# A change to a kernel

A Trainium2 kernel in raw Bass. Each change is traced through the code before it is run; then its result is given, and at the end why.

## The inputs

The reference program's inputs, by name, type and shape:

~~~text
x: float32 [2048, 512]
adj: float32 [2048, 2048]
L0_gnn_adj_scaling_factor: float32 []
L0_gnn_weight: float32 [512, 512]
L0_gnn_wgt_alpha: float32 []
L0_gnn_act_alpha: float32 []
L0_gnn_act_alpha2: float32 []
L1_gnn_W1: float32 [512, 64]
L1_gnn_W2: float32 [64, 64]
L1_gnn_W3: float32 [512, 64]
L1_gnn_U1_0: float32 [512, 512]
L1_gnn_U1_1: float32 [512, 512]
L1_gnn_U2_0: float32 [512, 512]
L1_gnn_U2_1: float32 [512, 512]
L1_gnn_gamma: float32 [512]
L1_gnn_beta: float32 [512]
~~~

## The kernel

This version passes the check below. Parts that the changes do not touch are left out, as marked.

~~~python
import numpy as np
import concourse.bass as bass
from concourse import mybir
from contextlib import ExitStack
F32, F16, I32 = mybir.dt.float32, mybir.dt.float16, mybir.dt.int32
ALU, ACT, AX = mybir.AluOpType, mybir.ActivationFunctionType, mybir.AxisListType
P = 128
N, D, DA = 2048, 512, 64
T = N // P
KC = D // P
G = 4
NG = T // G
CH = 512
NC = N // CH
ROUND = 12582912.0
EPS = 1e-5
SX, SW, SA, SV = 2.0 ** 10, 2.0 ** 8, 2.0 ** 10, 2.0 ** 8
# ... lines 18 to 42 left out
RUN = 4
# ... lines 44 to 61 left out
class Chain:
    def __init__(self, eng, sem, base=0):
        self.eng, self.sem, self.base, self.n = eng, sem, base, 0
    def __call__(self, ins, behind=0):
        self.n += 1
        ins.then_inc(self.sem, 1)
        self.eng.wait_ge(self.sem, self.base + self.n - behind)
    def free(self, ins):
        self.n += 1
        ins.then_inc(self.sem, 1)
def build(nc, x, adjT, scal, w, W1T, W2, W3, U10, U11, U20, U21, gamma, beta, out):
    ctx = ExitStack()
    with ctx:
        def sb(name, shape, dt):
            return ctx.enter_context(nc.sbuf_tensor(name, shape, dt))
        def bank(name):
            return ctx.enter_context(nc.psum_tensor(name, [P, CH], F32))
        def sem(name):
            return ctx.enter_context(nc.semaphore(name))
# ... lines 81 to 89 left out
        XR = sb("XR", [P, T, 2, D], F16)
        VR = sb("VR", [P, T, 2, D], F16)
        x_all = XR[:, :, :, :].rearrange("p t h d -> p t (h d)").bitcast(F32)
        E = sb("E", [P, 2 * G, N], F32)
# ... lines 94 to 96 left out
        turns = sb("turns", [P, 2, 2, T, P], F16)
        AT, ET = turns[:, 0, :, :, :], turns[:, 1, :, :, :]
        EC = ET.rearrange("p h t c -> p (h t) c").rearrange("p (k h b) c -> p k h b c", k=NC, h=2)
        WS = sb("WS", [P, N], F32)
        UW = sb("UW", [P, KC, 2, D], F16)
        UV = sb("UV", [P, KC, 2, D], F16)
        AH = sb("AH", [P, T, P], F16)
        WPK = sb("WPK", [P, KC, 2, P], F16)
        order = sb("order", [P, N], F16)[:, :]
        XF = sb("XF", [P, D], F32)
        XHL = sb("XHL", [P, 2, D], F16)
        XT = sb("XT", [P, 2, KC, P], F16)
        PKf = sb("PKf", [P, P], F32)
        WF = sb("WF", [P, D], F32)
        UO = sb("UO", [P, D], F32)
        RT = sb("RT", [P, D], F32)
        VHL = sb("VHL", [P, 2, D], F16)
        AD = sb("AD", [P, D], F32)
        ident = sb("ident", [P, P], F16)
        ident32 = sb("ident32", [P, P], F32)
        minus = sb("minus", [P, P], F16)
        diag = sb("diag", [P, 2, 2, P], F16)
        id_sw = sb("id_sw", [P, P], F16)
        sc = sb("sc", [P, 32], F32)
# ... lines 121 to 126 stand in the diff
        ls = sb("ls", [P, 2 * G, NC], F32)
        lq = sb("lq", [P, 2 * G, 2], F32)
        tot = sb("tot", [P, 2 * G], F32)
        nmx = sb("nmx", [P, 2 * G], F32)
        g4 = sb("g4", [P, 27, G], F32)
        squares = sb("squares", [P, N // 2], mybir.dt.bfloat16)
        w8 = sb("w8", [P, G, WIN], F32)
        cand = sb("cand", [P, G, 8 * PARTS], F32)
        win = sb("win", [P, G, 1 + WIDE], F32)
        run = sb("run", [P, G, 1 + WIDE], F32)
        gate = sb("gate", [P, G, 1 + WIDE], F32)
        ge = sb("ge", [P, G, 1 + WIDE], F32)
        h8 = sb("h8", [P, G, WIN], F32)
        flag = sb("flag", [P, 32], F32)
        fq = sb("fq", [P, 4], F32)
        frs = rstd
        ZT = Khl[:, 0, 0:2 * D].bitcast(F32)
        BATCHES = NG - 1
        fin_y = [E[:, b, :] for b in range(NG - 1)]
        fin_x = [u[:, :, :, :].rearrange("p k h d -> p (k h d)").bitcast(F32) for u in (UW, UV)] + [E[:, NG - 1, :]]
        fin_y, fin_x = ([u.rearrange("p (t d) -> p t d", t=G) for u in us] for us in (fin_y, fin_x))
        end_x = XR[:, 0:G, :, :].rearrange("p t h d -> p t (h d)").bitcast(F32)
        mean_w = PKf
        bet, X1B = XHL[:, :, :].rearrange("p h d -> p (h d)").bitcast(F32), WF
# ... lines 151 to 153 left out
        sup = E[:, 0:2, :].rearrange("p a n -> p (a n)").bitcast(F16).rearrange("p (t d) -> p t d", t=T)
        U10p = E[:, 2, :].bitcast(F16).rearrange("p (k h d) -> p k h d", k=KC, h=2)
        U11p = E[:, 3, :].bitcast(F16).rearrange("p (k h d) -> p k h d", k=KC, h=2)
        raw = E[:, 4:6, :]
        misc = E[:, 6, :].rearrange("p (a d) -> p a d", a=4)
        X1T, tmp, own = misc[:, 0, :], misc[:, 1, :], misc[:, 2, 2 * P:3 * P]
        key_sums = misc[:, 2, 0:2 * P].rearrange("p (h c) -> p h c", h=2)
        to_round = VR[:, :, :, :].rearrange("p t h d -> p t (h d)").bitcast(F32)
        xq = [ET[:, h, :, :].rearrange("p t c -> p (t c)").rearrange("p (t d) -> p t d", t=G) for h in range(2)]
        wq = E[:, 7, 0:N // 2].bitcast(F16).rearrange("p (k d) -> p k d", k=KC)
        w1t = E[0:DA, 7, N // 2:N // 2 + D]
        w2s = E[0:DA, 7, N // 2 + D:N // 2 + D + DA]
        w3s = misc[:, 3, 0:KC * DA].rearrange("p (k d) -> p k d", k=KC)
        w_raw = ET[:, :, :, :].rearrange("p h t c -> p (h t c)").bitcast(F32).rearrange("p (k d) -> p k d", k=KC)
        u_raw = WS[:, :].rearrange("p (k d) -> p k d", k=KC)
        u_parts = (U10p, U11p, UW, UV)
        at_hi = (AT[:, 0, :, :], AH[:, :, :])
        LB = [bank("LB0"), bank("LB1")]
        TB = [bank("TB0"), bank("TB1")]
        LOGITS = LB + TB
        AB, RB, XB, UB = bank("AB"), bank("RB"), bank("XB"), bank("UB")
        (s_const, s_ident, s_scal, s_win, s_uin, s_wsmall, s_gb, s_vmean, s_wstat, s_wvar, s_lnvar, s_quantw, s_wscale,
         s_uscaled, s_upart_h, s_upart_l, s_lnpow, s_xq, s_xqT, s_xqTc, s_mm1, s_mm1r, s_sup, s_w12, s_wpk) = [sem(n) for n in (
            "s_const", "s_ident", "s_scal", "s_win", "s_uin", "s_wsmall", "s_gb", "s_vmean", "s_wstat", "s_wvar", "s_lnvar",
            "s_quantw", "s_wscale", "s_uscaled", "s_upart_h", "s_upart_l", "s_lnpow", "s_xq", "s_xqT", "s_xqTc",
# ... lines 179 to 185 stand in the diff
            "s_raw", "s_ah", "s_al", "s_mm2", "s_atout", "s_x1", "s_x1b", "s_x1out", "s_var", "s_pow")]
        s_xf, s_xh, s_xl, s_xout, s_xT, s_xTh, s_xTs, s_xTc, s_u, s_ue, s_uout, s_v, s_ve, s_vh, s_vl, s_vout, \
            s_pk, s_pkc, s_pklo = [sem(n) for n in (
                "s_xf", "s_xh", "s_xl", "s_xout", "s_xT", "s_xTh", "s_xTs", "s_xTc", "s_u", "s_ue", "s_uout",
                "s_v", "s_ve", "s_vh", "s_vl", "s_vout", "s_pk", "s_pkc", "s_pklo")]
        s_lf, s_lc, s_sq, s_max, s_exp, s_any, s_kept, s_rden = [
            sem(n) for n in ("s_lf", "s_lc", "s_sq", "s_max", "s_exp", "s_any", "s_kept", "s_rden")]
        s_a = sem("s_a")
        s_et = [sem(f"s_et{c}") for c in range(NC)]
        s_atinh = [sem(f"s_atinh{h}") for h in range(2)]
        s_atinl, s_rh, s_adin, s_r, s_re, s_rsum, s_rout, s_xr, s_vr = [sem(n) for n in (
            "s_atinl", "s_rh", "s_adin", "s_r", "s_re", "s_rsum", "s_rout", "s_xr", "s_vr")]
        s_w, s_wf, s_wh, s_wl = [sem(n) for n in ("s_w", "s_wf", "s_wh", "s_wl")]
        s_zin, s_y, s_yout, s_fvar, s_frs, s_res, s_out = [sem(n) for n in (
            "s_zin", "s_y", "s_yout", "s_fvar", "s_frs", "s_res", "s_out")]
        s_finx, s_finy = ([sem(f"{n}{b}") for b in range(NG - 1)] for n in ("s_finx", "s_finy"))
        s_endx, s_end = sem("s_endx"), sem("s_end")
        s_xin = [sem(f"s_xin{b}") for b in range(NG)]
        c_dve, c_act = sem("c_dve"), sem("c_act")
        opened = [s_a, s_lc, s_sq, s_mm1, s_mm1r, s_y, s_yout, s_pkc, s_pklo, s_re, s_rout,
                  s_wf, s_ue, s_uout, s_ve, s_vl, s_vout, s_x1out, s_xl, s_xT, s_xqT, s_xqTc]
        block = ctx.enter_context(nc.Block())
        def weights_src(u):
            return u.rearrange("(k p) d -> p k d", p=P)
# ... lines 210 to 233 left out
        def bank_of(s, g, c):
            return (AB, RB)[(first_use(s, g) + c) % 2]
# ... lines 236 to 238 left out
        def _(sp):
            sp.dma_start(w_raw, weights_src(w)).then_inc(s_win, 16)
            sp.dma_start(sc[:, 0:4], scal.partition_broadcast(P)).then_inc(s_scal, 16)
            for b in range(NG):
                sp.dma_start(x_all[:, G * b:G * b + G, :], x[G * P * b:G * P * (b + 1)].rearrange("(t p) d -> p t d", p=P)
# ... lines 244 to 247 left out
            def u_in(n):
                if n:
                    sp.wait_ge(s_upart_h, n)
                    sp.wait_ge(s_upart_l, n)
                sp.dma_start(u_raw, weights_src((U10, U11, U20, U21)[n])).then_inc(s_uin, 16)
            u_in(0)
            sp.dma_start(bet, beta.partition_broadcast(P)).then_inc(s_gb, 16)
            sp.dma_start(raw[:, 0, :], adjT[0]).then_inc(s_raw, 16)
            u_in(1)
# ... lines 257 to 263 left out
                sp.wait_ge(s_ue, t + 1 + OPEN)
                sp.dma_start(xu10_d[t], UO[:, :]).then_inc(s_uout, 16)
            def adj_in(t):
                sp.wait_ge(s_raw, 16 * t)
                sp.wait_ge(s_ah, t - 1)
                sp.wait_ge(s_diag, t - 1)
                sp.dma_start(raw[:, t % 2, :], adjT[t]).then_inc(s_raw, 16)
            def at_out(t, h):
                sp.wait_ge(s_ah, t + 1)
                sp.wait_ge(s_al, t + 1)
                if t:
                    sp.wait_ge(s_atout, 16 * t)
                sp.dma_start(adj_parts[t], turns[:, h, :, :, :].rearrange("p h t c -> p h (t c)")
                             ).then_inc(s_atout, 16)
            def diag_out(t):
                sp.wait_ge(s_diag, t + 1)
                if t:
                    sp.wait_ge(s_diagout, 16 * t + 16)
                sp.dma_start(adj_parts[t, :, :, t * P:(t + 1) * P], diag[:, t % 2, :, :]).then_inc(s_diagout, 16)
            def l0_tile(t, odd):
                l0_stores(t)
                at_out(t + 1, odd)
                adj_in(t + 3)
# ... lines 287 to 295 stand in the diff
            diag_out(0)
            u_in(3)
            for t in range(1, T - 3):
                l0_tile(t, (t + 1) % 2)
            for t in range(T - 3, T - 1):
                l0_stores(t)
                at_out(t + 1, (t + 1) % 2)
                diag_out(t)
                post0_stores(t - 1)
            sp.wait_ge(s_mm2, T - 1)
            sp.wait_ge(s_atout, 16 * T)
            sp.wait_ge(s_diagout, 16 * T)
            sp.dma_start(at_hi[0].rearrange("p t c -> p (t c)"), adj_parts[0, :, 0]).then_inc(s_atinh[0], 16)
            sp.dma_start(at_hi[1].rearrange("p t c -> p (t c)"), adj_parts[1, :, 0]).then_inc(s_atinh[1], 16)
            l0_stores(T - 1)
            post0_stores(T - 2)
            post0_stores(T - 1)
            diag_out(T - 1)
            def at_hi_in(rs, t, odd):
                sp.wait_ge(s_rh, t - 1 + rs * T)
                sp.dma_start(at_hi[odd].rearrange("p t c -> p (t c)"), adj_parts[t, :, 0]).then_inc(s_atinh[odd], 16)
            def at_lo_in(rs, t):
                sp.wait_ge(s_r, t + rs * T)
# ... lines 319 to 460 left out
        def _(pool):
# ... lines 462 to 467 left out
            q.memset(ident32[:, :], 0.0).then_inc(s_ident, 1)
            q.memset(minus[:, :], 0.0).then_inc(s_ident, 1)
            pool.wait_ge(s_ident, 4)
            for m, v in ((ident, 1.0), (id_sw, SW), (ident32, 1.0), (minus, -1.0)):
                q.affine_select(out=m[:, :], in_=m[:, :], compare_op=ALU.not_equal, fill=v, base=0,
                                pattern=[[-1, P]], channel_multiplier=1).then_inc(s_ident, 1)
            q.memset(mean_w[:, :], 1.0 / P).then_inc(s_const, 1)
            q.memset(powc[:, 0, :], -0.5).then_inc(s_const, 1)
            q.memset(powc[:, 1, :], 0.5).then_inc(s_const, 1)
            q.memset(Plz[:, :], 0.0).then_inc(s_const, 1)
            pool.wait_ge(s_const, 3)
            pool.wait_ge(s_wvar, 1)
            q.tensor_tensor(sc[:, 11:12], sc[:, 10:11], powc[:, 0, 0:1], ALU.pow).then_inc(s_wscale, 1)
            q.memset(order[:, 0:1], 1.0).then_inc(s_order, 1)
            for k in range(LOG_N):
                pool.wait_ge(s_order, k + 1)
                q.tensor_scalar(order[:, 2 ** k:2 ** (k + 1)], order[:, 0:2 ** k], 2.0 ** k, None,
                                ALU.add).then_inc(s_order, 1)
            def ln_root(b):
                tiles = slice(G * b, G * b + G)
                pool.wait_ge(s_lnvar, b + 1)
                q.tensor_tensor(rstd[:, tiles], rstd[:, tiles], powc[:, 0, tiles], ALU.pow).then_inc(s_lnpow, 1)
            def u_lo(n):
                pool.wait_ge(s_upart_h, n + 1)
                q.tensor_tensor(u_parts[n][:, :, 1, :], u_raw, u_parts[n][:, :, 0, :],
                                ALU.subtract).then_inc(s_upart_l, 1)
            u_lo(0)
            for b in range(NG):
                ln_root(b)
            pool.wait_ge(s_sup, NG)
            u_lo(1)
            def x_lo(n, halves):
                pool.wait_ge(s_xf, n + 1)
                pool.wait_ge(s_xh, n + 1)
                q.tensor_tensor(halves[:, 1, :], XF[:, :], halves[:, 0, :], ALU.subtract).then_inc(s_xl, 1)
            def pk_lo(n, s, t, before, count):
                i = bass.ts(t, P)
                pool.wait_ge(s_pkc, n + 1 + OPEN)
                pool.wait_ge(before, count + OPEN)
                q.tensor_tensor(Plz[0:DA, i], PKf[0:DA, :], Phh[0:DA, i], ALU.subtract).then_inc(s_pklo, 1)
                pool.wait_ge(s_pklo, 2 * n + 1 + OPEN)
                q.tensor_tensor(Khl[DA:P, s, i], PKf[DA:P, :], Khl[DA:P, s, i], ALU.subtract).then_inc(s_pklo, 1)
                pool.wait_ge(s_pklo, 2 * n + 2 + OPEN)
            def v_lo(m, halves=VHL):
                pool.wait_ge(s_vh, m + 1)
                q.tensor_tensor(halves[:, 1, :], RT[:, :], halves[:, 0, :], ALU.subtract).then_inc(s_vl, 1)
            def of(halves, t):
                return halves[:, bass.ds(t, 1), :, :].rearrange("p o h d -> p (o h) d")
            def l0(t):
                pool.wait_ge(s_var, t + 1)
                q.tensor_tensor(sc[:, 14:15], sc[:, 13:14], powc[:, 0, 0:1], ALU.pow).then_inc(s_pow, 1)
            def x1_beta(t):
                pool.wait_ge(s_x1, t + 1)
                pool.wait_ge(s_x1out, 16 * t + OPEN)
                q.tensor_tensor(X1B[:, :], X1T, bet, ALU.add).then_inc(s_x1b, 1)
# ... lines 523 to 532 left out
            u_lo(2)
            l0_tile(1)
            u_lo(3)
# ... lines 536 to 551 left out
            def post(t, last=False):
# ... lines 553 to 556 left out
                q.tensor_tensor(XHL[:, 1, :], WF[:, :], XHL[:, 0, :], ALU.subtract).then_inc(s_wl, 1)
# ... lines 558 to 591 left out
        def _(pe):
# ... lines 593 to 596 left out
            mm(LB[0][:, 0:2], mean_w[:, :], sc[:, 5:7], start=True, stop=True).then_inc(s_wstat, 1)
# ... lines 598 to 602 left out
            banks = (AB, RB)
            def xq_transposed(b, i):
                t = b * G + i
                pe.wait_ge(s_xq, b + 1)
                pe.wait_ge(s_xqTc, max(t - 1, 0) + OPEN)
                for k in range(KC):
                    ins = tr(TB[i % 2][:, :].bitcast(F16)[:, k * P:(k + 1) * P], xq[b % 2][:, i, k * P:(k + 1) * P], ident[:, :])
                ins.then_inc(s_xqT, 1)
            def xq_product(b, i):
                t = b * G + i
                pe.wait_ge(s_xqTc, t + 1 + OPEN)
                pe.wait_ge(s_mm1r, max(t - 1, 0) + OPEN)
# ... lines 615 to 623 left out
            def adj_product_hi(t, h):
                pe.wait_ge(s_ah, t + 1)
                pe.wait_ge(s_x1, t)
                for j in range(T):
                    mm(AB[:, :], turns[:, h, 0, j, :], sup[:, j, :], start=(j == 0), stop=False)
            def adj_product_lo(t, h, n=None):
                pe.wait_ge(s_al, t + 1)
                for j in range(T):
                    if j == T // 4 and n is not None:
                        x_halves_turned(n)
                    mm(AB[:, :], turns[:, h, 1, j, :], sup[:, j, :], start=False, stop=(j == T - 1))
# ... lines 635 to 671 left out
            def post0(n):
# ... lines 673 to 676 left out
                three(RB[:, :], xh, xl, lambda k: U11p[:, k, 0, :], lambda k: U11p[:, k, 1, :]).then_inc(s_v, 1)
                pe.wait_ge(s_wpk, 4)
                pk_product(n, XB)
            def post0_last(n):
# ... lines 681 to 685 left out
                three(RB[:, :], xh, xl, lambda k: U11p[:, k, 0, :], lambda k: U11p[:, k, 1, :]).then_inc(s_v, 1)
            pe.wait_ge(s_sup, NG)
# ... lines 688 to 707 left out
            def logits(s, g):
# ... lines 709 to 711 left out
                if g == 0:
# ... lines 713 to 715 left out
                    for t in range(G):
                        for c in range(NC):
# ... lines 718 to 721 left out
                            r_products(0, r, r % 2, (AB, RB)[r % 2], n, n + 2)
# ... lines 723 to 756 left out
            def r_one(rs, t):
# ... lines 758 to 760 left out
                r_products(rs, t, t % 2, (AB, RB)[t % 2], R_HI if woven else 0, R_ALL)
            def r_span(rs, a, b):
                with pe.Fori(a, b, 2) as t:
                    if a != T - R_LATE + 1:
                        pe.wait_ge(s_re, t - 1 + rs * T + OPEN)
                    r_products(rs, t, 1, RB, 0, R_ALL)
                    pe.wait_ge(s_re, t + rs * T + OPEN)
                    r_products(rs, t + 1, 0, AB, 0, R_ALL)
# ... lines 769 to 856 left out
                x_turned(n)
                x_rest(n)
                pe.wait_ge(s_ue, n + OPEN)
                pe.wait_ge(s_pkc, n + OPEN)
                pe.wait_ge(s_xTc, n + 1)
                pk_product(n, UB)
                w_product(T - 1)
                pe.wait_ge(s_pkc, n + 1 + OPEN)
                u_product(T - 1)
            step_order(0, logits, nothing, r_one, r_span, group_start, pairs, last_post)
            step_order(1, logits, nothing, r_one, r_span, group_start, pairs, last_post)
        @block.scalar
        def _(act):
            a = nc.scalar.activation
            def u_hi(n):
                act.wait_ge(s_uin, 16 * (n + 1))
                a(u_raw, u_raw, ACT.Copy, scale=SW).then_inc(s_uscaled, 1)
                act.wait_ge(s_uscaled, n + 1)
                a(u_parts[n][:, :, 0, :], u_raw, ACT.Copy).then_inc(s_upart_h, 1)
            def xq_copied(t):
                act.wait_ge(s_xqT, t + 1 + OPEN)
                act.wait_ge(s_mm1, max(t - 1, 0) + OPEN)
                a(XT[:, t % 2, :, :].rearrange("p k c -> p (k c)"),
# ... lines 880 to 895 stand in the diff
                for i in range(1, G):
                    xq_copied(G * b + i)
# ... lines 898 to 906 stand in the diff
            def x_hi(t):
                act.wait_ge(s_xf, t + 1)
                a(XR[:, bass.ds(t, 1), 0, :].rearrange("p o d -> p (o d)"), XF[:, :], ACT.Copy).then_inc(s_xh, 1)
            def xT_halves(n):
                act.wait_ge(s_xT, n + 1 + OPEN)
                a(XT[:, :, :, :].rearrange("p h k c -> p (h k c)"), XB[:, :].bitcast(F16), ACT.Copy).then_inc(s_xTc, 1)
            def xT_hi(n):
                act.wait_ge(s_xT, n + 1 + OPEN)
                a(XT[:, 0, :, :].rearrange("p k c -> p (k c)"), XB[:, :], ACT.Copy).then_inc(s_xTh, 1)
            def xT_lo(n):
                act.wait_ge(s_xTs, n - T + 1)
                a(XT[:, 1, :, :].rearrange("p k c -> p (k c)"), XB[:, :], ACT.Copy).then_inc(s_xTc, 1)
            def pk(n, s, t, bank):
                i, scale = bass.ts(t, P), SV / (SX * SW)
                act.wait_ge(s_pk, n + 1)
                act.wait_ge(s_pklo, 2 * n + OPEN)
                a(PKf[:, :], bank[:, 0:P], ACT.Copy, scale=scale).then_inc(c_act, 1)
                a(Phh[0:DA, i], bank[0:DA, 0:P], ACT.Copy, scale=scale).then_inc(c_act, 1)
                a(Phh[DA:P, i], bank[0:DA, 0:P], ACT.Copy, scale=scale).then_inc(c_act, 1)
                a(Khl[0:DA, s, i], bank[DA:P, 0:P], ACT.Copy, scale=scale).then_inc(c_act, 1)
                a(Khl[DA:P, s, i], bank[DA:P, 0:P], ACT.Copy, scale=scale).then_inc(s_pkc, 1)
            def v_hi(t):
                a(VR[:, bass.ds(t, 1), 0, :].rearrange("p o d -> p (o d)"), RT[:, :], ACT.Copy).then_inc(s_vh, 1)
            def post0(t, last=False):
                if last:
                    pk(t, 0, t, XB)
                act.wait_ge(s_u, t + 1)
                act.wait_ge(s_uout, 16 * t + OPEN)
                a(UO[:, :], UB[:, :], ACT.Copy, scale=SV / (SX * SW)).then_inc(s_ue, 1)
                if not last:
                    x_hi(t + 1)
                act.wait_ge(s_v, t + 1)
                act.wait_ge(s_vl, t + OPEN)
                a(RT[:, :], RB[:, :], ACT.Copy, scale=SV / (SX * SW)).then_inc(s_ve, 1)
                act.wait_ge(s_ve, t + 1 + OPEN)
                v_hi(t)
                if not last:
                    pk(t, 0, t, XB)
            def l0_tile(t):
                turn_free(t + 1)
                adj_hi(t + 1)
                xT_halves(t - 1)
# ... lines 949 to 954 stand in the diff
            u_hi(3)
            with act.Fori(2, T - 1) as t:
                l0_tile(t)
            xT_halves(T - 2)
            post0(T - 2)
            xT_halves(T - 1)
            post0(T - 1, True)
            def logits_out(qq, slot, chunks=range(NC)):
                for c in chunks:
                    act.wait_ge(s_lf, NC * qq + c + 1)
                    a(E[:, slot, c * CH:(c + 1) * CH], LOGITS[c][:, :], ACT.Copy, scale=1.0 / (SV * SV),
                      accum_out=ls[:, bass.ds(slot, 1), c:c + 1].rearrange("p a b -> p (a b)")).then_inc(s_lc, 1)
            def squared(qq, slot):
                act.wait_ge(s_lc, NC * qq + NC + OPEN)
                for h in range(2):
                    act.wait_ge(s_sq, (squares_done(qq - T - 1) if qq > T else 0) + h + OPEN)
                    a(squares[:, :], E[:, slot, h * N // 2:(h + 1) * N // 2], ACT.Square,
                      accum_out=lq[:, bass.ds(slot, 1), h]).then_inc(s_sq, 1)
            def slot_free(qq):
                for c in range(NC):
                    act.wait_ge(s_et[c], 16 * qq + 16)
            def logits(s, g):
                gq = s * NG + g
# ... lines 978 to 987 left out
            def terms(s, g, tiles=range(G)):
                gq = s * NG + g
                for t in tiles:
# ... lines 991 to 996 left out
                    a(E[:, slot, :], E[:, slot, :], ACT.Exp, bias=nmx[:, slot:slot + 1],
                      accum_out=tot[:, slot:slot + 1]).then_inc(s_exp, 1)
            def r_half(rs, t, late=False):
                r = t + rs * T
                act.wait_ge(s_rsum, r + 1)
                if late:
                    act.wait_ge(s_u, 2 * T)
                    a(XR[:, bass.ds(t, 1), 0, :].rearrange("p o d -> p (o d)"), RT[:, :], ACT.Copy).then_inc(s_vh, 1)
                else:
                    act.wait_ge(s_vout, 16 * t + OPEN)
                    a(VHL[:, 0, :], RT[:, :], ACT.Copy).then_inc(s_vh, 1)
            def r_out(rs, t, bank, late=False, half=True):
# ... lines 1009 to 1015 left out
                a(RT[:, :], bank[:, :], ACT.Copy, scale=rinv[:, bass.ds(t, 1)]).then_inc(s_re, 1)
                if rs == 0 and half:
                    r_half(rs, t, late)
            def r_one(rs, t):
                r_out(rs, t, (AB, RB)[t % 2], t >= T - R_LATE)
            def r_span(rs, a, b):
                late = rs == 0 and a >= T - R_LATE
                with act.Fori(a, b, 2) as t:
                    r_out(rs, t, RB, late)
                    r_out(rs, t + 1, AB, late)
            def post_out(t):
# ... lines 1027 to 1029 left out
                a(UO[:, :], UB[:, :], ACT.Copy, scale=SV / (SX * SW)).then_inc(s_ue, 1)
            def w_out(t):
                act.wait_ge(s_w, t + 1)
                act.wait_ge(s_wl, t)
                a(WF[:, :], XB[:, :], ACT.Copy, scale=SV / (SX * SW)).then_inc(s_wf, 1)
                act.wait_ge(s_wf, t + 1 + OPEN)
                act.wait_ge(s_xout, 16 * t)
                a(XHL[:, 0, :], WF[:, :], ACT.Copy).then_inc(s_wh, 1)
            def a_out(s, g, t, slot, bank):
                act.wait_ge(s_a, NC * (t + s * T + 1) + OPEN)
                act.wait_ge(s_rden, s * NG + g + 1)
                if s == 0:
                    act.wait_ge(s_xl, T + OPEN)
                    act.wait_ge(s_xT, t + T + OPEN)
                    a(XF[:, :], bank[:, :], ACT.Copy, scale=rden[:, slot:slot + 1]).then_inc(s_xf, 1)
                else:
# ... lines 1046 to 1050 left out
                    a(y[:, :], bank[:, :], ACT.Copy, scale=rden[:, slot:slot + 1]).then_inc(s_ue, 1)
# ... lines 1052 to 1098 left out
                post_out(T - 1)
            step_order(0, logits, terms, r_one, r_span, group_start, pairs, last_post)
            step_order(1, logits, terms, r_one, r_span, group_start, pairs, last_post)
        @block.vector
        def _(dve):
            v = nc.vector
            ch = Chain(dve, c_dve)
            dve.wait_ge(s_win, 16)
            for k in range(KC):
                i = v.bn_stats(st6[:, k, :], w_raw[:, k, :])
            ch(i)
            ch(v.bn_aggr(sc[:, 16:18], st6[:, :, :].rearrange("p a b -> p (a b)")))
            ch(v.tensor_tensor(sc[:, 6:7], sc[:, 16:17], sc[:, 16:17], ALU.mult))
            ch(v.tensor_tensor(sc[:, 6:7], sc[:, 6:7], sc[:, 17:18], ALU.add))
            dve.wait_ge(s_scal, 16)
            v.tensor_copy(sc[:, 5:6], sc[:, 16:17]).then_inc(s_vmean, 1)
            dve.wait_ge(s_wstat, 1)
            NW = D * D
            ch(v.tensor_copy(sc[:, 7:9], LB[0][:, 0:2]))
            ch(v.tensor_tensor(sc[:, 9:10], sc[:, 7:8], sc[:, 7:8], ALU.mult))
            ch(v.tensor_tensor(sc[:, 9:10], sc[:, 8:9], sc[:, 9:10], ALU.subtract))
            v.tensor_scalar(sc[:, 10:11], sc[:, 9:10], NW / (NW - 1.0), None, ALU.mult).then_inc(s_wvar, 1)
            ch(v.reciprocal(sc[:, 18:22], sc[:, 0:4]))
            ch(v.tensor_scalar(sc[:, 22:23], sc[:, 2:3], 1.0 / 15, None, ALU.mult))
# ... lines 1123 to 1133 stand in the diff
                    (ch if i == G - 1 else ch.free)(v.bn_stats(st6[:, i, :], x_all[:, G * b + i, :]))
                for i in range(G):
# ... lines 1136 to 1170 stand in the diff
                ct(v.tensor_scalar(AD[:, KC * DA:2 * KC * DA], w3s.rearrange("p k d -> p (k d)"), SW, None, ALU.mult))
                for wi in range(2):
                    src = AD[:, wi * KC * DA:(wi + 1) * KC * DA].rearrange("p (k c) -> p k c", k=KC)
                    c = slice(wi * DA, (wi + 1) * DA)
                    v.tensor_copy(WPK[:, :, 0, c], src).then_inc(s_wpk, 1)
                    dve.wait_ge(s_wpk, 2 * wi + 1)
                    v.tensor_tensor(WPK[:, :, 1, c], src, WPK[:, :, 0, c], ALU.subtract).then_inc(s_wpk, 1)
            def adj_sums(t):
                dve.wait_ge(s_raw, 16 * t + 16)
                v.tensor_reduce(key_sums[:, t % 2, :], raw[:, t % 2, :].rearrange("p (j c) -> p c j", j=T), AX.X,
                                ALU.add).then_inc(s_part, 1)
            def adj_lo(t):
                dve.wait_ge(s_ah, t + 1)
# ... lines 1184 to 1200 stand in the diff
                ct(v.tensor_tensor(own, raw[:, t % 2, bass.ts(t, P)], ident32[:, :], ALU.add))
                dve.wait_ge(s_diagout, 16 * t)
# ... lines 1203 to 1208 stand in the diff
                    adj_sums(t + 1)
                    adj_lo(t + 1)
                if not last and not first:
                    own_block(t + 1, ct)
                dve.wait_ge(s_mm2, t + 1)
                dve.wait_ge(s_x1b, t)
                ct(v.tensor_scalar(sc[:, 25:26], LB[0][:, 0:1], 2.0, 1.0, ALU.mult, ALU.add))
                ct(v.tensor_scalar(sc[:, 25:26], sc[:, 25:26], 1e-12, SA, ALU.max, ALU.mult))
                v.scalar_tensor_tensor(X1T, AB[:, :], sc[:, 24:25], x_all[:, t, :], ALU.mult, ALU.add).then_inc(s_x1, 1)
                dve.wait_ge(s_x1, t + 1)
                ct(v.bn_stats(st6[:, 0, :], X1T))
                ct.free(v.reciprocal(rinv[:, bass.ds(t, 1)], sc[:, 25:26]))
                ct(v.bn_aggr(mv[:, 0, :], st6[:, 0, :]))
                v.tensor_scalar(sc[:, 13:14], mv[:, 0, 1:2], EPS, None, ALU.add).then_inc(s_var, 1)
                dve.wait_ge(s_pow, t + 1)
                dve.wait_ge(s_xl, t + OPEN)
                ct(v.tensor_scalar(tmp, X1T, mv[:, 0, 0:1], sc[:, 14:15], ALU.subtract, ALU.mult))
                v.tensor_scalar(XF[:, :], tmp, 0.0, SX, ALU.max, ALU.mult).then_inc(s_xf, 1)
                assert ct.n == per0 - (3 if last or first else 1)
# ... lines 1228 to 1236 stand in the diff
            with dve.Fori(1, T - 1) as t:
                layer0(t)
                v.tensor_copy(sc[:, 26:27], sc[:, 25:26]).then_inc(c_dve, 1)
            dve.wait_ge(c_dve, base + per0 * (T - 1))
            layer0(T - 1, True)
            base -= 3
            base += per0 * T
            def row(k):
                return g4[:, k, :]
            junk = [WS[:, :].bitcast(mybir.dt.bfloat16)[:, h * N:(h + 1) * N] for h in range(2)]
            def s_of(e, t, k, op):
                return v.scalar_tensor_tensor(junk[t % 2], e, g4[:, k, t:t + 1], e, op, ALU.mult,
                                              accum_out=g4[:, F_, t:t + 1])
            def bisect(e, t):
                c = slice(t, t + 1)
                lo, hi, u, f, tgt, a1, a2 = (g4[:, k, c] for k in (LO, HI, U, F_, TGT, A1, A2))
                v.memset(lo, E_LOW)
                v.memset(hi, E_TOP)
                v.drain()
                with dve.Fori(0, BISECT):
                    v.tensor_tensor(u, lo, hi, ALU.add)
                    v.drain()
                    v.tensor_scalar(u, u, 0.5, None, ALU.mult)
# ... lines 1260 to 1272 left out
            def rank_equals(e, t):
# ... lines 1274 to 1277 left out
                v.tensor_tensor(rest, g4[:, TGT, t:t + 1], g4[:, F_, t:t + 1], ALU.subtract)
# ... lines 1279 to 1297 left out
                free = [cnt[1 - k][:, h * (N // RUN):(h + 1) * (N // RUN)].unsqueeze(1) for h in range(2)]
                v.tensor_copy(free[0], runs[:, :, RUN - 1].unsqueeze(1))
                v.drain()
                before = free[running(free, 0, N // RUN)][:, 0, :N // RUN - 1]
# ... lines 1302 to 1326 left out
            def first_guess(g, gq, ct):
                tiles, sl = slots_of(g)
                def moments():
# ... lines 1330 to 1337 left out
                    ct(v.scalar_tensor_tensor(row(VAR), row(MSQ), 1.0 / N, row(A1), ALU.mult, ALU.subtract))
# ... lines 1339 to 1347 left out
                ct.free(v.tensor_scalar(row(LNU).bitcast(I32), row(A1), -PER_E / 2, UNIT, ALU.mult, ALU.add))
# ... lines 1349 to 1351 left out
            def few_left(ct):
                ct.free(v.scalar_tensor_tensor(row(CAPU), row(U), FEW, row(TGT), ALU.mult, ALU.is_ge))
# ... lines 1354 to 1357 left out
            def by_width(ct, aim, last):
                per_sig = TOP_P / (2 * PHI_P)
                ct(v.tensor_tensor(row(D_), row(F_), row(TGT), ALU.subtract))
                ct.free(v.tensor_copy(g4[:, UP:DP + 1, :], g4[:, U:D_ + 1, :]))
# ... lines 1362 to 1364 left out
                ct.free(v.scalar_tensor_tensor(row(X_), row(A1), per_sig, row(RS), ALU.mult, ALU.mult))
                ct(v.scalar_tensor_tensor(row(LOW), row(A1), 0.0, row(A2), ALU.min, ALU.mult))
                ct.free(v.tensor_scalar(row(LOW), row(LOW), -BELOW_BEND * TOP_P, 1.0, ALU.mult, ALU.add))
                if ABOVE_BEND[s]:
                    ct(v.scalar_tensor_tensor(row(DU), row(A1), 0.0, row(A2), ALU.max, ALU.mult))
                    ct.free(v.scalar_tensor_tensor(row(LOW), row(DU), -ABOVE_BEND[s] * TOP_P, row(LOW), ALU.mult,
# ... lines 1371 to 1382 left out
            def by_slope(ct, aim):
                per_sig = TOP_P / (2 * PHI_P)
                ct.free(v.tensor_tensor(row(SU), row(U), row(UP), ALU.add))
                ct.free(v.tensor_tensor(row(DU), row(U), row(UP), ALU.subtract))
                ct.free(v.tensor_tensor(row(X_), row(U), row(RS), ALU.mult))
                few_left(ct)
                ct(v.tensor_tensor(row(D_), row(F_), row(TGT), ALU.subtract))
                ct.free(v.tensor_tensor(row(DD), row(D_), row(DP), ALU.subtract))
                ct.free(v.scalar_tensor_tensor(row(A1), row(U), aim, row(D_), ALU.mult, ALU.add))
                ct(v.reciprocal(row(SU), row(SU)))
                ct.free(v.scalar_tensor_tensor(row(DD), row(DD), -1.0, row(DD), ALU.mult, ALU.max))
                ct(v.tensor_tensor(row(DU), row(DU), row(SU), ALU.mult))
                ct.free(v.scalar_tensor_tensor(row(DD), row(U), INERTIA, row(DD), ALU.mult, ALU.add))
                ct(v.scalar_tensor_tensor(row(DU), row(DU), -1.0, row(DU), ALU.mult, ALU.max))
                ct.free(v.reciprocal(row(DD), row(DD)))
# ... lines 1398 to 1408 left out
            def search(g, gq, ct):
                tiles, sl = slots_of(g)
                if s == 0:
# ... lines 1412 to 1415 left out
                    ct.free(v.tensor_tensor(row(LNU), row(LNU), row(MEAN), ALU.subtract))
# ... lines 1417 to 1420 left out
                for it in range(SEARCH_N - 1):
                    for slot, t in tiles:
                        if it == 0:
                            dve.wait_ge(s_exp, G * gq + t + 1)
                            if t == G - 1:
                                ct(v.tensor_scalar(row(TGT), tot[:, sl], TOP_P, None, ALU.mult))
                                ct.free(v.reciprocal(row(A2), row(TGT)))
                                ct(v.tensor_scalar(row(DLO), tot[:, sl], 1.0 - TOP_P, None, ALU.mult))
                                ct.free(v.tensor_tensor(row(RS), row(A2), row(SIG), ALU.mult))
# ... lines 1430 to 1434 left out
                for slot, t in tiles:
# ... lines 1436 to 1443 left out
            def halved(slot, ct):
# ... lines 1445 to 1447 left out
                v.scalar_tensor_tensor(lo, kept, SE, hi, ALU.mult, ALU.subtract).then_inc(s_kept, 1)
# ... lines 1449 to 1459 left out
            def settle(g, gq, ct):
                tiles, sl = slots_of(g)
                wide = [P, G, WIDE]
                below = win[:, :, 1:]
                ct.free(v.tensor_tensor(win[:, :, 0], row(DLO), row(F_), ALU.subtract))
                ct.free(v.tensor_reduce(row(FULL), cand[:, :, 7:8 * PARTS:8], AX.X, ALU.max))
# ... lines 1466 to 1472 left out
                dve.wait_ge(c_dve, ct.base + ct.n)
# ... lines 1474 to 1477 left out
                ct.free(v.tensor_tensor(row(FULL), row(FULL), win[:, :, WIDE], ALU.max))
                ct(v.tensor_reduce(row(THR), run[:, :, 1:], AX.X, ALU.max))
                ct.free(v.tensor_tensor(run[:, :, 1:], below, row(THR).unsqueeze(2).broadcast_to(wide), ALU.is_equal))
                ct(v.tensor_tensor(row(FULL), row(FULL), row(THR), ALU.is_ge))
                ct(v.tensor_tensor(run[:, :, 1:], run[:, :, 1:], ge[:, :, 0:WIDE], ALU.mult))
                ct.free(v.tensor_tensor(row(FULL), row(FULL), ge[:, :, 0], ALU.max))
# ... lines 1484 to 1486 left out
                ct.free(v.tensor_scalar(row(BAD), row(BAD), 1.0, None, ALU.add))
# ... lines 1488 to 1491 left out
                for k in range(1, 4):
                    i = v.tensor_copy(fq[0:32, k:k + 1], fq[32 * k:32 * k + 32, 0:1])
                    (ct if k == 3 else ct.free)(i)
                ct(v.tensor_reduce(turned[0:32, 0:1], fq[0:32, :], AX.X, ALU.max))
                v.transpose(total[0:32, :], turned[0:32, :]).then_inc(s_any, 1)
                ct.free(masked(tiles[0][0], 0, THR))
                first_kept = ct.base + ct.n
# ... lines 1499 to 1509 left out
                with dve.If(any_flag != NEVER):
                    v.drain()
                    for slot, t in tiles:
                        repaired(slot, t)
                    masked(tiles[0][0], 0, THR)
                    v.drain()
                dve.wait_ge(c_dve, first_kept)
                for slot, t in tiles:
# ... lines 1518 to 1521 left out
                    if t == G // 2 - 1 and g < NG - 1 and early(g + 1) < G:
                        largest(g + 1, gq + 1, ct, slice(early(g + 1), G))
# ... lines 1524 to 1527 left out
            start = base
            for s in range(2):
                SEARCH_N = SEARCH[s]
                for g in range(NG):
                    ct = Chain(dve, c_dve, start)
                    gq = g + s * NG
                    if s and g == 0:
                        v.memset(lq[:, 2:G, 1], 0.0).then_inc(s_sqd, 1)
                        for t in range(2, G):
                            largest(g, gq, ct, slice(0 if t == 2 else t, t + 1))
# ... lines 1538 to 1541 left out
                    elif g == 0:
                        largest(g, gq, ct, slice(0, G))
                    first_guess(g, gq, ct)
                    search(g, gq, ct)
                    if g < NG - 1:
                        largest(g + 1, gq + 1, ct, slice(0, early(g + 1)))
                    settle(g, gq, ct)
                    start += ct.n
            ch = Chain(dve, c_dve, start)
            def normed(tiles, nth):
                n = len(tiles)
                first = tiles[0][0]
                for k, (m, y, x1) in enumerate(tiles):
                    (ch if k == n - 1 else ch.free)(v.bn_stats(st6[:, k, :], y))
                for k, (m, y, x1) in enumerate(tiles):
                    (ch if k == n - 1 else ch.free)(v.bn_aggr(mv[:, m, :], st6[:, k, :]))
                v.tensor_scalar(frs[:, first:first + n], mv[:, first:first + n, 1], EPS * SV * SV, None,
                                ALU.add).then_inc(s_fvar, 1)
                for k, (m, y, x1) in enumerate(tiles):
                    (ch if k == n - 1 else ch.free)(v.scalar_tensor_tensor(y, y, mv[:, m, 0:1], gam[:, :], ALU.subtract,
                                                                           ALU.mult))
                dve.wait_ge(s_frs, nth)
                for k, (m, y, x1) in enumerate(tiles):
# ... lines 1565 to 1602 left out
~~~

## The check

Each version is built for the chip and then run in the instruction-level simulator with its race detector on. The run must end, and the outputs must be finite and agree with the reference within bounds. A version can fail by a data race, a semaphore race, a deadlock, NaN or inf, wrong values, a read of memory that it has not written, or a refusal by the build. The simulator fills memory that was never written with NaN and refuses most reads of bytes that still belong to an earlier tile.

## Change 1, to the kernel above

~~~diff
--- before.py
+++ after.py
@@ -121,6 +121,7 @@
         mv = sb("mv", [P, T, 2], F32)
         st6 = sb("st6", [P, 4, 6], F32)
         rstd = sb("rstd", [P, T], F32)
+        ln_scale = sb("ln_scale", [P, 2, T], F32)
         powc = sb("powc", [P, 2, T], F32)
         rinv = sb("rinv", [P, T], F32)
         rden = sb("rden", [P, 2 * G], F32)
@@ -179,7 +180,7 @@
             "s_mm1", "s_mm1r", "s_sup", "s_w12", "s_wpk")]
         s_part = sem("s_part")
         s_sqd = sem("s_sqd")
-        s_lifted = sem("s_lifted")
+        s_lnscale, s_relu = sem("s_lnscale"), sem("s_relu")
         s_diag, s_diagout = sem("s_diag"), sem("s_diagout")
         s_order = sem("s_order")
         s_raw, s_ah, s_al, s_mm2, s_atout, s_x1, s_x1b, s_x1out, s_var, s_pow = [sem(n) for n in (
@@ -287,9 +288,9 @@
                 diag_out(t)
                 post0_stores(t - 1)
             adj_in(1)
-            u_in(2)
             at_out(0, 0)
             adj_in(2)
+            u_in(2)
             l0_stores(0)
             at_out(1, 1)
             adj_in(3)
@@ -880,16 +881,19 @@
                   TB[t % 2][:, :].bitcast(F16)[:, 0:D], ACT.Copy).then_inc(s_xqTc, 1)
             def support_out(t):
                 act.wait_ge(s_mm1, t + 1 + OPEN)
-                a(to_round[:, t, :], (AB, RB)[t % 2][:, :], ACT.Copy, scale=sc[:, 22:23]).then_inc(s_mm1r, 1)
-            def support_rounded(b):
-                tiles = slice(G * b, G * b + G)
-                act.wait_ge(s_lifted, b + 1)
-                a(sup[:, tiles, :], to_round[:, tiles, :], ACT.Copy, bias=-ROUND).then_inc(s_sup, 1)
+                a(to_round[:, t, :], (AB, RB)[t % 2][:, :], ACT.Relu, scale=sc[:, 27:28]).then_inc(s_mm1r, 1)
+            def relu(b):
+                act.wait_ge(s_lnscale, b + 1)
+                for t in range(G * b, G * b + G):
+                    a(to_round[:, t, :], x_all[:, t, :], ACT.Relu, scale=ln_scale[:, 0, t:t + 1],
+                      bias=ln_scale[:, 1, t:t + 1]).then_inc(s_relu, 1)
             def adj_hi(t):
                 act.wait_ge(s_raw, 16 * t + 16)
                 a(turns[:, t % 2, 0, :, :].rearrange("p t c -> p (t c)"), raw[:, t % 2, :], ACT.Copy,
                   scale=SA).then_inc(s_ah, 1)
-            u_hi(0)
+            relu(0)
+            relu(1)
+            relu(2)
             adj_hi(0)
             for b in range(NG):
                 xq_copied(G * b)
@@ -898,9 +902,8 @@
                     support_out(G * b + i - 1)
                 support_out(G * b + G - 1)
                 if b == 0:
-                    u_hi(1)
-                else:
-                    support_rounded(b - 1)
+                    relu(3)
+                    u_hi(0)
             def turn_free(t):
                 act.wait_ge(s_mm2, t - 1)
                 act.wait_ge(s_atout, 16 * t - 16)
@@ -949,6 +952,7 @@
                 post0(t - 1)
             act.wait_ge(s_mm1, T + OPEN)
             adj_hi(1)
+            u_hi(1)
             u_hi(2)
             x_hi(0)
             l0_tile(1)
@@ -1123,11 +1127,19 @@
             ch(v.tensor_scalar(sc[:, 23:24], sc[:, 1:2], 1.0 / 7, None, ALU.mult))
             ch(v.tensor_scalar(sc[:, 24:25], sc[:, 3:4], 1.0 / (15 * SA), sc[:, 0:1], ALU.mult, ALU.mult))
             ch(v.tensor_tensor(sc[:, 24:25], sc[:, 24:25], sc[:, 18:19], ALU.mult))
+            ch(v.tensor_tensor(sc[:, 27:28], sc[:, 22:23], sc[:, 23:24], ALU.mult))
+            ch(v.tensor_scalar(sc[:, 27:28], sc[:, 27:28], sc[:, 21:22], 15.0, ALU.mult, ALU.mult))
             dve.wait_ge(s_wscale, 1)
             ch(v.tensor_scalar(w_raw, w_raw, sc[:, 7:8], sc[:, 11:12], ALU.subtract, ALU.mult))
             ch(v.tensor_scalar(w_raw, w_raw, sc[:, 19:20], 1.0, ALU.mult, ALU.min))
             ch(v.tensor_scalar(w_raw, w_raw, -1.0, 7.0, ALU.max, ALU.mult))
             v.tensor_scalar(wq, w_raw, ROUND, ROUND, ALU.add, ALU.subtract).then_inc(s_quantw, 1)
+            def x_scale(b):
+                tiles = slice(G * b, G * b + G)
+                dve.wait_ge(s_lnpow, b + 1)
+                ch(v.tensor_scalar(ln_scale[:, 0, tiles], rstd[:, tiles], sc[:, 20:21], 15.0, ALU.mult, ALU.mult))
+                v.scalar_tensor_tensor(ln_scale[:, 1, tiles], mv[:, tiles, 0], -1.0, ln_scale[:, 0, tiles], ALU.mult,
+                                       ALU.mult).then_inc(s_lnscale, 1)
             for b in range(NG):
                 dve.wait_ge(s_xin[b], 16)
                 for i in range(G):
@@ -1136,35 +1148,27 @@
                     (ch if i == G - 1 else ch.free)(v.bn_aggr(mv[:, G * b + i, :], st6[:, i, :]))
                 tiles = slice(G * b, G * b + G)
                 v.tensor_scalar(rstd[:, tiles], mv[:, tiles, 1], EPS, None, ALU.add).then_inc(s_lnvar, 1)
+                if b:
+                    x_scale(b - 1)
+            x_scale(NG - 1)
             ch(v.memset(gate[:, :, :], 1.0))
             ch.free(v.memset(gate[:, :, 0], 0.0))
             ch(v.memset(flag[:, :], 0.0))
             def quantise_x(b):
-                tiles = slice(G * b, G * b + G)
-                dve.wait_ge(s_lnpow, b + 1)
-                for i in range(G):
-                    t = G * b + i
-                    (ch if i == G - 1 else ch.free)(v.tensor_scalar(
-                        to_round[:, t, :], x_all[:, t, :], mv[:, t, 0:1], rstd[:, t:t + 1], ALU.subtract, ALU.mult))
-                u = to_round[:, tiles, :]
-                ch(v.tensor_scalar(u, u, 0.0, sc[:, 20:21], ALU.max, ALU.mult))
-                ch(v.tensor_scalar(u, u, 1.0, 15.0, ALU.min, ALU.mult))
+                u = to_round[:, G * b:G * b + G, :]
+                dve.wait_ge(s_relu, G * b + G)
+                ch(v.tensor_scalar(u, u, 15.0, ROUND, ALU.min, ALU.add))
                 if b >= 2:
                     dve.wait_ge(s_xqT, G * (b - 1) + OPEN)
                 else:
                     dve.wait_ge(s_quantw, 1)
-                v.tensor_scalar(xq[b % 2], u, ROUND, ROUND, ALU.add, ALU.subtract).then_inc(s_xq, 1)
+                v.tensor_scalar(xq[b % 2], u, ROUND, None, ALU.subtract).then_inc(s_xq, 1)
             def quantise_support(b):
                 tiles = slice(G * b, G * b + G)
                 dve.wait_ge(s_mm1r, G * (b + 1) + OPEN)
                 u = to_round[:, tiles, :]
-                ch(v.tensor_scalar(u, u, sc[:, 23:24], 0.0, ALU.mult, ALU.max))
-                ch(v.tensor_scalar(u, u, sc[:, 21:22], 15.0, ALU.mult, ALU.mult))
-                if b < NG - 1:
-                    v.tensor_scalar(u, u, 15.0, ROUND, ALU.min, ALU.add).then_inc(s_lifted, 1)
-                else:
-                    ch(v.tensor_scalar(u, u, 15.0, ROUND, ALU.min, ALU.add))
-                    v.tensor_scalar(sup[:, tiles, :], u, ROUND, None, ALU.subtract).then_inc(s_sup, 1)
+                ch(v.tensor_scalar(u, u, 15.0, ROUND, ALU.min, ALU.add))
+                v.tensor_scalar(sup[:, tiles, :], u, ROUND, None, ALU.subtract).then_inc(s_sup, 1)
             def wpk_parts(ct):
                 dve.wait_ge(s_w12, 1)
                 ct(v.tensor_scalar(AD[:, 0:KC * DA], LB[1][:, 0:KC * DA], SW, None, ALU.mult))
@@ -1184,17 +1188,6 @@
                 v.scalar_tensor_tensor(turns[:, t % 2, 1, :, :].rearrange("p t c -> p (t c)"), raw[:, t % 2, :], SA,
                                        turns[:, t % 2, 0, :, :].rearrange("p t c -> p (t c)"), ALU.mult,
                                        ALU.subtract).then_inc(s_al, 1)
-            quantise_x(0)
-            quantise_x(1)
-            quantise_x(2)
-            quantise_support(0)
-            quantise_x(3)
-            quantise_support(1)
-            quantise_support(2)
-            quantise_support(3)
-            adj_lo(0)
-            adj_sums(0)
-            base = ch.n
             per0 = 9
             def own_block(t, ct):
                 dve.wait_ge(s_diag, t)
@@ -1203,6 +1196,19 @@
                 ct(v.tensor_scalar(diag[:, t % 2, 0, :], own, SA, None, ALU.mult))
                 v.scalar_tensor_tensor(diag[:, t % 2, 1, :], own, SA, diag[:, t % 2, 0, :], ALU.mult,
                                        ALU.subtract).then_inc(s_diag, 1)
+            quantise_x(0)
+            quantise_x(1)
+            quantise_x(2)
+            adj_lo(0)
+            adj_sums(0)
+            own_block(0, ch)
+            quantise_support(0)
+            quantise_x(3)
+            wpk_parts(ch)
+            quantise_support(1)
+            quantise_support(2)
+            quantise_support(3)
+            base = ch.n
             def layer0(t, last=False, first=False):
                 ct = Chain(dve, c_dve, t * per0 + base)
                 if not last:
@@ -1228,9 +1234,7 @@
             base = ch.n
             layer0(0, first=True)
             ct = Chain(dve, c_dve, base + per0 - 3)
-            own_block(0, ct)
             own_block(1, ct)
-            wpk_parts(ct)
             base += ct.n - 2
             v.tensor_copy(sc[:, 26:27], sc[:, 25:26]).then_inc(c_dve, 1)
             dve.wait_ge(c_dve, base + per0)
~~~

### Trace

1. The diff, in order.
 - SBUF gains `ln_scale` `[P, 2, T]` F32, 128 bytes a partition.
 - Semaphore `s_lifted` goes; `s_lnscale` and `s_relu` come.
 - SP: `u_in(2)` moves from before `at_out(0, 0)` to after `adj_in(2)`.
 - ACT: `support_out` becomes Relu with scale `sc[:, 27:28]`. `support_rounded` goes, and `relu(b)` reads `x_all` and `ln_scale` and writes `to_round`.
 - ACT order: `u_hi(0)` at the head is replaced by `relu(0)`, `relu(1)`, `relu(2)`. After the first batch come `relu(3)` and `u_hi(0)`. `u_hi(1)` moves to after `adj_hi(1)`.
 - DVE: two ops write `sc[:, 27:28]`, and `x_scale(b)` is new. `quantise_x` and `quantise_support` are shorter.
 - DVE order: `adj_lo(0)`, `adj_sums(0)`, `own_block(0, ch)` and `wpk_parts(ch)` move earlier, and `base` is taken later.
 - The Pool block has no hunk.

2. Operands of the new ops. `ln_scale[:, 0, t:t+1]` and `[:, 1, t:t+1]` are [P, 1] fp32 in SBUF, used as scale and bias of an activation; the Trainium skill's page "ScalarE: Activation LUTs" says scale and bias may be per-partition pointer operands. `sc[:, 27:28]` is written by the first new tensor_tensor from columns 22 and 23, then by a tensor_scalar reading columns 27 and 21. Column 21 is in `v.reciprocal(sc[:, 18:22], sc[:, 0:4])`, and each op is followed by a chain wait. ACT first reads column 27 in `support_out(0)`, after `s_mm1`, which follows `s_xq`, an increment placed later on DVE than those chain waits. Legal and written.

3. Chain counts. Is the base still consistent? `layer0(0, first=True)` leaves its chain at per0 - 3 = 6. `ct = Chain(dve, c_dve, base + per0 - 3)` then takes `own_block(1, ct)`, with two `ct` calls (the add into `own` and the tensor_scalar into `diag`), so `ct.n` is 2 and `base += ct.n - 2` adds 0. The `tensor_copy` adds one: 6 + 2 + 1 = 9, and `dve.wait_ge(c_dve, base + per0)` waits for base + 9. The calls of `own_block(0, ch)` and `wpk_parts(ch)` are in `ch.n` before `base = ch.n`. The counts agree.

4. `x_scale(b)`: who supplies `rstd`? DVE writes var + EPS and increments `s_lnvar`; Pool's `ln_root(b)` waits `s_lnvar >= b + 1`, takes the power in place and increments `s_lnpow`; `x_scale` opens with `dve.wait_ge(s_lnpow, b + 1)`. Its first op is waited for by `ch`, the second increments `s_lnscale`. The data order is sound, provided that Pool gets to `ln_root`.

5. Does Pool get there? Its printed stream after the `order` loop is:
 - `u_lo(0)`, whose first line is `pool.wait_ge(s_upart_h, n + 1)`, so it waits for `s_upart_h >= 1`;
 - `for b in range(NG): ln_root(b)`, giving `s_lnpow` 1 to 4;
 - `pool.wait_ge(s_sup, NG)`, then `u_lo(1)`.
 These statements stand consecutively in the Pool body, and the diff touches none of them. `s_lnpow` therefore stays 0 until `s_upart_h` is 1.

6. Who increments `s_upart_h`? Only `u_hi(n)` on ACT in the printed lines: `a(u_parts[n][:, :, 0, :], u_raw, ACT.Copy).then_inc(s_upart_h, 1)`. Before the change `u_hi(0)` was the first ACT work and needed only `s_uin >= 16`, which SP's `u_in(0)` supplies without any wait of its own. After the change the ACT stream is `relu(0)`, `relu(1)`, `relu(2)`, `adj_hi(0)`, then batch 0 of the copies, `relu(3)`, and only then `u_hi(0)`.

7. Does `relu(0)` pass with `s_upart_h` at 0? It opens with `act.wait_ge(s_lnscale, b + 1)`, that is `s_lnscale >= 1`. The sole incrementer is `x_scale(0)` on DVE, called in the batch loop at b = 1. DVE takes batch 0 statistics (`s_lnvar` 1), batch 1 statistics (`s_lnvar` 2), then stands at `s_lnpow >= 1`. The cycle closes: ACT in `relu(0)` waits for DVE, DVE in `x_scale(0)` waits for Pool, Pool in `u_lo(0)` waits for ACT's `u_hi(0)`, which is behind `relu(0)` on ACT's own stream. Values at the standstill are `s_lnvar` = 2, `s_lnpow` = 0, `s_lnscale` = 0, `s_upart_h` = 0.

8. Can an engine slip past? Each wait is in its engine's instruction stream, and the skill's overview gives each engine one stream and its own program counter, synchronised only through semaphores. No `OPEN` credit applies: `s_lnpow`, `s_lnscale` and `s_upart_h` are not in `opened`. The printed ACT body from its start to `relu(0)` holds only definitions and no call of `u_hi`. The cycle does not depend on timing.

9. Does anything earlier fail first? DVE's own start needs `s_win`, `s_scal`, `s_wstat` and `s_wscale`. `s_wscale` comes from Pool before the `order` loop and thus before `u_lo(0)`, so that part runs. `s_quantw` and both statistics batches proceed as before. The only added accesses reached are the two writes of `sc[:, 27:28]`, on one engine with chain waits.

10. Later places, briefly. `quantise_x(b)` waits `s_relu >= 4(b + 1)`, matching four increments per `relu`. Dropping `support_rounded` leaves DVE as the single incrementer of `s_sup`, four times, meeting `s_sup >= NG`. `wpk_parts(ch)` now waits `s_w12` earlier; the PE lines that feed it are partly left out, so nothing rests on them. `u_in(2)` waits `s_upart_h >= 2`, with `u_hi(1)` after `adj_hi(1)`; `adj_in(1)` and `at_out(0, 0)` precede it on SP, which suits that order. None of this is reached.

11. Weighing. The three-engine cycle of steps 5 to 7 is certain on every schedule and lies at the opening of the run, before any `relu` output exists. The forecast is that ACT, DVE and Pool stop for ever, with PE and SP stuck behind them, and that the run does not end.

Verdict before the run: it deadlocks (chance of passing: 2 in 100).

### Result

The version deadlocked.

~~~text
DeadlockException: Deadlock detected!
simulate(): machine quiescent with 34 timeline(s) still parked — deadlock:
  core 0 I-1370: parked on SemWait { wait: SyncWait { sync_type: semaphore, id: 114, ant_name: Some("s_upart_h"), wait_mode: sem_ge_imm, wait_value: Some(1), wait_reg: None }, receive_overhead_ns: 35 }
  core 0 I-1917: parked on SemWait { wait: SyncWait { sync_type: semaphore, id: 117, ant_name: Some("s_xq"), wait_mode: sem_ge_imm, wait_value: Some(1), wait_reg: None }, receive_overhead_ns: 12 }
  core 0 I-65: parked on SemWait { wait: SyncWait { sync_type: semaphore, id: 114, ant_name: Some("s_upart_h"), wait_mode: sem_ge_imm, wait_value: Some(1), wait_reg: None }, receive_overhead_ns: 0 }
  core 0 I-7142: parked on SemWait { wait: SyncWait { sync_type: semaphore, id: 127, ant_name: Some("s_lnscale"), wait_mode: sem_ge_imm, wait_value: Some(1), wait_reg: None }, receive_overhead_ns: 8 }
[cut]
~~~

## Trying a fix

Steps 5 to 7 found this cycle. In the printed part, which is cut, I-7142 parked on `s_lnscale` >= 1 is ACT's `relu(0)`, and I-1370 or I-65, on `s_upart_h` >= 1, is Pool's `u_lo(0)`. Pool must run `ln_root` first; `u_hi(0)` can stay late.

~~~diff
--- before.py
+++ after.py
@@ -493,7 +493,7 @@
                 q.tensor_tensor(u_parts[n][:, :, 1, :], u_raw, u_parts[n][:, :, 0, :],
                                 ALU.subtract).then_inc(s_upart_l, 1)
-            u_lo(0)
             for b in range(NG):
                 ln_root(b)
+            u_lo(0)
             pool.wait_ge(s_sup, NG)
             u_lo(1)
~~~

The four `ln_root` calls need only `s_lnvar`, which DVE supplies, so `s_lnpow`, `s_lnscale` and `relu` follow; `u_hi(0)` then frees `u_lo(0)`. No count or space changes. `u_in(1)` waits longer on SP, yet raw tile 0 is already requested. The remaining risk is what the deadlock hid: the earlier `wpk_parts(ch)` and `own_block(0, ch)`, of which the `s_w12` ordering of the first rests partly on left-out PE lines. These are likely sound, so a pass is favoured. Chance of passing: 82 in 100.

The patched version passed the check.

The pass confirms the cycle and clears the doubt over the earlier `wpk_parts(ch)` and `own_block(0, ch)` within the check; the patched version was not run on a chip. The patch cures the fault and adds no needless order: `u_hi(0)` stands behind `relu(3)`, which waits `s_lnscale` >= 4, so all four `ln_root` calls had to precede `u_lo(0)` anyway. No part of the change is given up. What `wpk_parts(ch)` needs from PE rests partly on left-out lines, so for that order only the passing run speaks.

## Why change 1 failed

The rule is that a wait blocks everything behind it in its engine's stream, as the Trainium skill's overview has it: one stream per engine, synchronised only through semaphores. Before the change `u_hi(0)` came first on ACT and needed only `s_uin`, which protected Pool's order. The skill's page "Debugging Trainium Hangs" names unsatisfiable semaphore waits as a cause, so a chip would be expected to hang too; not run.

The trace in hindsight. The forecast was right, and steps 5 to 7 decided it. Recounted: 6 + 2 + 1 = 9 for `per0`; `s_lnvar` stands at 2, because `x_scale(0)` is called at b = 1 after the second increment; `s_relu` reaches 4(b + 1). The result agrees with step 9 that nothing fails earlier. Step 10 left the earlier wait on `s_w12` open, since PE lines are left out; the passing run of the patched version, which keeps that order, shows that it does not deadlock.

To carry over. When work on one engine comes to stand behind a wait that it did not stand behind before, follow that wait back through every engine that feeds it, including an engine without a hunk, and check that none must first pass a wait for the moved work.
